# A change to a kernel

A Trainium2 kernel in raw Bass. Each change is traced through the code before it is run; then its result is given, and at the end why.

## The inputs

From the reference program:

~~~python
kernel_name = 'mk_dlrm_tower_d1_rec_r8_7ed6f2'
~~~

The reference program's inputs, by name, type and shape:

~~~text
r_dense_features: float32 [2048, 128]
ids: int32 [2048, 26]
tbl_0: float32 [1250, 128]
tbl_1: float32 [1250, 128]
tbl_2: float32 [1000, 128]
tbl_3: float32 [1250, 128]
tbl_4: float32 [125000, 128]
tbl_5: float32 [12500, 128]
tbl_6: float32 [1000, 128]
tbl_7: float32 [1000, 128]
tbl_8: float32 [1250, 128]
tbl_9: float32 [1250, 128]
tbl_10: float32 [12500, 128]
tbl_11: float32 [12500, 128]
tbl_12: float32 [1250, 128]
tbl_13: float32 [1000, 128]
tbl_14: float32 [1250, 128]
tbl_15: float32 [12500, 128]
tbl_16: float32 [1000, 128]
tbl_17: float32 [12500, 128]
tbl_18: float32 [1000, 128]
tbl_19: float32 [1250, 128]
tbl_20: float32 [12500, 128]
tbl_21: float32 [12500, 128]
tbl_22: float32 [12500, 128]
tbl_23: float32 [1250, 128]
tbl_24: float32 [1000, 128]
tbl_25: float32 [1250, 128]
W_top1: float32 [607, 512]
b_top1: float32 [512]
W_top2: float32 [512, 256]
b_top2: float32 [256]
W_top3: float32 [256, 1]
~~~

## The kernel

This version passes the check below.

~~~python
import concourse.bass as bass
from concourse import mybir
from contextlib import ExitStack
P = 128
BATCH = 2048
DIM = 128
FEATS = 27
SLOTS = 32
TILE = 128
TILES = 4
BLOCK = 2 * TILE
PAIR_ROWS = FEATS * (FEATS - 1) // 2
TURNS = BATCH // (TILES * TILE)
HID1, HID2 = 512, 256
SMALL = [2, 6, 7, 13, 16, 18, 24]
LARGE = [f for f in range(FEATS - 1) if f not in SMALL]
SMALL_ROWS = 1000
CHUNKS = 8
ROWS_P = SMALL_ROWS // CHUNKS
NS, NL = len(SMALL), len(LARGE)
GROUPS = [(0, 1, 3), (4, 1, 3), (9, 1, 4), (13, 2, 2), (16, 2, 3), (21, 1, 4), (26, 1, 1)]
NG = len(GROUPS)
COLS = FEATS - 1
QUADS = BLOCK // 4
QB = 4
GRAMS = QUADS // (2 * QB)
UNF = [list(range(f, min(f + 4, COLS))) for f in range(0, COLS, 4)]
K1 = [(k, min(P, PAIR_ROWS - k)) for k in range(0, PAIR_ROWS, P)]
M1, M2 = HID1 // P, HID2 // P
def pair_offset(f):
    return f * (FEATS - 1) - f * (f - 1) // 2
def dlrm_kernel(nc, dense, ids, ids_small, tables, w1, b1, w2, b2, w3, identity, row_numbers, out):
    fp32, f32r, i32 = mybir.dt.float32, mybir.dt.float32r, mybir.dt.int32
    ALU = mybir.AluOpType
    ACT = mybir.ActivationFunctionType
    dense_v = dense.rearrange("(r t p) d -> r t p d", t=TILES, p=TILE)
    ids_v = ids.rearrange("(r t p) f -> r t p f", t=TILES, p=TILE)
    ids_small_v = ids_small.rearrange("f (r h b) -> r h f b", h=2, b=BLOCK)
    ctx = ExitStack()
    with ctx:
        def sb(name, shape, dt=fp32):
            return ctx.enter_context(nc.sbuf_tensor(name, shape, dt))
        def pb(name, shape):
            return ctx.enter_context(nc.psum_tensor(name, shape, fp32))
        def sem(name):
            return ctx.enter_context(nc.semaphore(name))
        ident = sb("ident", [P, P])
        rownum = sb("rownum", [P, CHUNKS])
        idx = sb("idx", [P, TILES, FEATS - 1], i32)
        rows = sb("rows", [P, TILES, 1 + NL, DIM])
        X = sb("X", [P, BLOCK, SLOTS])
        dense_T = sb("dense_T", [P, 2, 4, QUADS])
        table_hi = sb("table_hi", [P, NS, CHUNKS, DIM], f32r)
        table_lo = sb("table_lo", [P, NS, CHUNKS, DIM], f32r)
        ids_b = sb("ids_b", [P, 2, NS, BLOCK], i32)
        onehot = sb("onehot", [P, 2, CHUNKS, BLOCK], f32r)
        grams = sb("grams", [P, QUADS, COLS])
        pairs = sb("pairs", [QUADS, 4, PAIR_ROWS])
        pairs_T = sb("pairs_T", [P, len(K1), 4, QUADS])
        h1 = sb("h1", [P, M1, BLOCK])
        h2 = sb("h2", [P, M2, BLOCK])
        y = sb("y", [1, TURNS, 2, QUADS, 4])
        w1d = sb("w1d", [P, 2, HID1])
        w1s = sb("w1s", [P, HID1])
        w1p = sb("w1p", [P, len(K1), HID1])
        w2_sb = sb("w2_sb", [P, M1, HID2])
        w3_sb = sb("w3_sb", [P, M2])
        b1_sb = sb("b1_sb", [P, M1])
        b2_sb = sb("b2_sb", [P, M2])
        raw = X[:, :, :].rearrange("p b s -> p (b s)")[:, 0:NS * CHUNKS * DIM].rearrange(
            "p (n c d) -> p n c d", n=NS, c=CHUNKS)
        pT = pb("pT", [P, 2, 512])
        pS = pb("pS", [P, 2, 512])
        pG = pb("pG", [P, 4, 512])
        s_idx = [sem(f"s_idx{t}") for t in range(TILES)]
        s_rows = [sem(f"s_rows{t}") for t in range(TILES)]
        s_dense = [sem(f"s_dense{t}") for t in range(TILES)]
        s_ids_b = [sem(f"s_ids_b{h}") for h in range(2)]
        s_raw = [sem(f"s_raw{n}") for n in range(NS)]
        s_const = sem("s_const")
        s_w = sem("s_w")
        s_out = sem("s_out")
        s_pool_gate = sem("s_pool_gate")
        s_pe_gate = sem("s_pe_gate")
        s_hi = sem("s_hi")
        s_lo = sem("s_lo")
        s_prep = sem("s_prep")
        s_tr = sem("s_tr")
        s_tr_dve = sem("s_tr_dve")
        s_tr_act = sem("s_tr_act")
        s_onehot = sem("s_onehot")
        s_sel = sem("s_sel")
        s_sel_out = sem("s_sel_out")
        s_gram = sem("s_gram")
        s_gram_dve = sem("s_gram_dve")
        s_gram_act = sem("s_gram_act")
        s_unf = sem("s_unf")
        s_unf_out = sem("s_unf_out")
        s_pt = sem("s_pt")
        s_pt_out = sem("s_pt_out")
        s_m1 = sem("s_m1")
        s_h1 = sem("s_h1")
        s_m2 = sem("s_m2")
        s_h2 = sem("s_h2")
        s_m3 = sem("s_m3")
        s_y = sem("s_y")
        NU, NK = len(UNF), len(K1)
        def nth(r, h, per_block, i):
            return r * (2 * per_block) + (h * per_block + i + 1)
        def tile_read(r, t):
            return (r - 1) * (TILES * NG) + (t + 1) * NG
        def turns(engine, turn):
            turn(0, True, False)
            with engine.Fori(1, TURNS - 1) as r:
                turn(r, False, False)
            turn(TURNS - 1, False, True)
        block = ctx.enter_context(nc.Block())
        @block.sync
        def _(sp):
            def load_idx(r, t):
                sp.dma_start(idx[:, t, :], ids_v[r, t]).then_inc(s_idx[t], 16)
            def load_dense(r, t):
                sp.dma_start(rows[:, t, 0, :], dense_v[r, t]).then_inc(s_dense[t], 16)
            def load_ids_b(r, h):
                sp.dma_start(ids_b[:, h], ids_small_v[r, h][None].broadcast_to([P, NS, BLOCK])).then_inc(
                    s_ids_b[h], 16)
            load_idx(0, 0)
            sp.dma_start(rownum[:, :], row_numbers).then_inc(s_const, 16)
            sp.dma_start(ident[:, :], identity).then_inc(s_const, 16)
            for t in range(1, TILES):
                load_idx(0, t)
            load_ids_b(0, 0)
            for n in range(NS):
                sp.dma_start(raw[0:ROWS_P, n], tables[SMALL[n]].rearrange("(p c) d -> p c d", c=CHUNKS)).then_inc(
                    s_raw[n], 16)
            for t in range(TILES):
                load_dense(0, t)
            load_ids_b(0, 1)
            sp.dma_start(w1d[:, 0, :], w1[0:P, :]).then_inc(s_w, 16)
            sp.dma_start(w1d[:, 1, :], w1[P + PAIR_ROWS:, :]).then_inc(s_w, 16)
            for i, (k, n) in enumerate(K1):
                sp.dma_start(w1p[0:n, i, :], w1[P + k:P + k + n, :]).then_inc(s_w, 16)
            sp.dma_start(w2_sb[:, :, :], w2.rearrange("(m p) n -> p m n", p=P)).then_inc(s_w, 16)
            sp.dma_start(w3_sb[:, :], w3).then_inc(s_w, 16)
            sp.dma_start(b1_sb[:, :], b1).then_inc(s_w, 16)
            sp.dma_start(b2_sb[:, :], b2).then_inc(s_w, 16)
            with sp.Fori(1, TURNS) as r:
                for h in range(2):
                    for t in (2 * h, 2 * h + 1):
                        sp.wait_ge(s_rows[t], r * (16 * NL))
                        load_idx(r, t)
                    sp.wait_ge(s_onehot, (r - 1) * (2 * NS) + (h + 1) * NS)
                    load_ids_b(r, h)
                    for t in (2 * h, 2 * h + 1):
                        sp.wait_ge(s_tr, tile_read(r, t))
                        load_dense(r, t)
            sp.wait_ge(s_y, 2 * TURNS)
            sp.dma_start(out.rearrange("b o -> o b"),
                         y[:, :, :, :, :].rearrange("p r h q s -> p (r h q s)")).then_inc(s_out, 16)
            sp.wait_ge(s_out, 16)
        @block.gpsimd
        def _(pool):
            def gather_turn(r, first, last):
                for t in range(TILES):
                    pool.wait_ge(s_idx[t], r * 16 + 16)
                    if not first:
                        pool.wait_ge(s_tr, tile_read(r, t))
                    pool.sem_inc(s_pool_gate, 1)
                    for i, f in enumerate(LARGE):
                        nc.gpsimd.indirect_dma_start(
                            out=rows[:, t, 1 + i, :], out_offset=None, in_=tables[f],
                            in_offset=bass.IndirectOffsetOnAxis(ap=idx[:, t, f:f + 1], axis=0),
                        ).then_inc(s_rows[t], 16)
            turns(pool, gather_turn)
        def tile_of_X(t):
            return X[:, (t % 2) * TILE:(t % 2 + 1) * TILE, :]
        def group_out(copy, t, i, bank):
            f0, step, n = GROUPS[i]
            src = pT[:, bank, 0:n * TILE].rearrange("p (f b) -> p f b", f=n)
            dst = tile_of_X(t)[:, :, f0:f0 + step * (n - 1) + 1:step].rearrange("p b f -> p f b")
            last = copy(dst, src)
            if i == 0:
                q0 = (t % 2) * (QUADS // 2)
                last = copy(dense_T[:, t // 2, :, q0:q0 + QUADS // 2],
                            pT[:, bank, 0:TILE].rearrange("p (q s) -> p s q", s=4))
            return last
        def groups_of(h, parity):
            for n in range(2 * NG):
                if n % 2 == parity:
                    yield 2 * h + n // NG, n % NG, n
        def gram_out(copy, k, bank):
            for s in range(4):
                q = slice(32 * s, 32 * s + 32)
                src = pG[q, 2 * bank:2 * bank + 2, 0:QB * 4 * COLS].rearrange(
                    "p b (q s f) -> p b q s f", q=QB, s=4)[:, :, :, s, :]
                dst = grams[q, 2 * QB * k:2 * QB * (k + 1), :].rearrange("p (b q) f -> p b q f", b=2)
                last = copy(dst, src)
            return last
        @block.scalar
        def _(act):
            def copy(dst, src):
                return nc.scalar.copy(dst, src)
            for n in range(NS):
                act.wait_ge(s_raw[n], 16)
                nc.scalar.copy(table_hi[0:ROWS_P, n], raw[0:ROWS_P, n]).then_inc(s_hi, 1)
            def select_out(r, h, n):
                act.wait_ge(s_sel, nth(r, h, NS, n))
                nc.scalar.copy(X[:, :, 1 + SMALL[n]], pS[:, (h * NS + n) % 2, 0:BLOCK]).then_inc(s_sel_out, 1)
            def pairs_T_out(r, h):
                for k, (_, n) in enumerate(K1):
                    act.wait_ge(s_pt, nth(r, h, NK, k))
                    nc.scalar.copy(pairs_T[0:n, k],
                                   pG[0:n, (NU + k) % 4, 0:BLOCK].rearrange("p (s q) -> p s q", s=4)).then_inc(
                        s_pt_out, 1)
            def h1_out(r, h):
                for m in range(M1):
                    act.wait_ge(s_m1, nth(r, h, M1, m))
                    nc.scalar.activation(h1[:, m, :], pG[:, (NU + NK + m) % 4, 0:BLOCK], ACT.Relu,
                                         bias=b1_sb[:, m:m + 1]).then_inc(s_h1, 1)
            def h2_out(r, h):
                for m in range(M2):
                    act.wait_ge(s_m2, nth(r, h, M2, m))
                    nc.scalar.activation(h2[:, m, :], pG[:, (NU + NK + M1 + m) % 4, 0:BLOCK], ACT.Relu,
                                         bias=b2_sb[:, m:m + 1]).then_inc(s_h2, 1)
            def y_out(r, h):
                act.wait_ge(s_m3, nth(r, h, 1, 0))
                nc.scalar.copy(y[:, r, h], pG[0:1, (NU + NK + M1 + M2) % 4, 0:BLOCK].rearrange(
                    "p (s q) -> p q s", s=4)).then_inc(s_y, 1)
            def finish(r, h, between):
                pairs_T_out(r, h)
                between(2)
                h1_out(r, h)
                between(4)
                h2_out(r, h)
                between(6)
                y_out(r, h)
            def turn(r, first, last):
                for h in range(2):
                    def selects(n0):
                        for n in range(n0, min(n0 + 2, NS)):
                            select_out(r, h, n)
                    if first and h == 0:
                        act.wait_ge(s_prep, 1)
                    selects(0)
                    if first and h == 0:
                        for n0 in (2, 4, 6):
                            selects(n0)
                        act.wait_ge(s_w, 16 * (6 + NK))
                    else:
                        finish(r if h else r - 1, 1 - h, selects)
                    for t, i, n in groups_of(h, 1):
                        act.wait_ge(s_tr, nth(r, h, 2 * NG, n))
                        group_out(copy, t, i, 1).then_inc(s_tr_act, 1)
                    for k in range(1, GRAMS, 2):
                        act.wait_ge(s_gram, nth(r, h, GRAMS, k))
                        gram_out(copy, k, 1).then_inc(s_gram_act, 1)
            turns(act, turn)
            finish(TURNS - 1, 1, lambda n0: None)
        @block.vector
        def _(dve):
            def copy(dst, src):
                return nc.vector.tensor_copy(dst, src)
            for n in range(NS):
                dve.wait_ge(s_hi, n + 1)
                nc.vector.tensor_tensor(table_lo[0:ROWS_P, n], raw[0:ROWS_P, n],
                                        table_hi[0:ROWS_P, n].bitcast(fp32), ALU.subtract).then_inc(s_lo, 1)
            dve.wait_ge(s_lo, NS)
            nc.vector.memset(X[:, :, FEATS:SLOTS], 0.0).then_inc(s_prep, 1)
            dve.wait_ge(s_w, 16 * (6 + NK))
            nc.vector.tensor_tensor(w1s[:, :], w1d[:, 0, :], w1d[:, 1, :], ALU.add).then_inc(s_prep, 1)
            dve.wait_ge(s_const, 32)
            def make_onehot(r, h, n):
                if n == 0:
                    dve.wait_ge(s_ids_b[h], r * 16 + 16)
                i = h * NS + n
                if not (isinstance(r, int) and r == 0 and i < 2):
                    dve.wait_ge(s_sel, r * (2 * NS) + (i - 1))
                for c in range(CHUNKS):
                    last = nc.vector.tensor_scalar(onehot[0:ROWS_P, i % 2, c, :], ids_b[0:ROWS_P, h, n, :],
                                                   rownum[0:ROWS_P, c:c + 1], None, ALU.is_equal)
                last.then_inc(s_onehot, 1)
            def unfold_out(r, h):
                for u, fs in enumerate(UNF):
                    dve.wait_ge(s_unf, nth(r, h, NU, u))
                    for j, f in enumerate(fs):
                        src = pG[0:QUADS, u % 4, j * P:(j + 1) * P].rearrange("q (s g) -> q s g", s=4)
                        n = FEATS - 1 - f
                        last = nc.vector.tensor_copy(pairs[:, :, pair_offset(f):pair_offset(f) + n],
                                                     src[:, :, f + 1:FEATS])
                    last.then_inc(s_unf_out, 1)
            def turn(r, first, last):
                for h in range(2):
                    if first and h == 0:
                        make_onehot(0, 0, 0)
                        make_onehot(0, 0, 1)
                    else:
                        unfold_out(r if h else r - 1, 1 - h)
                    for n in range(2, NS):
                        make_onehot(r, h, n)
                    for t, i, n in groups_of(h, 0):
                        dve.wait_ge(s_tr, nth(r, h, 2 * NG, n))
                        group_out(copy, t, i, 0).then_inc(s_tr_dve, 1)
                    for k in range(0, GRAMS, 2):
                        dve.wait_ge(s_gram, nth(r, h, GRAMS, k))
                        gram_out(copy, k, 0).then_inc(s_gram_dve, 1)
                    if not (last and h == 1):
                        for n in range(2):
                            make_onehot(r + h, 1 - h, n)
            turns(dve, turn)
            unfold_out(TURNS - 1, 1)
        @block.tensor
        def _(pe):
            def select(r, h, n):
                i = h * NS + n
                pe.wait_ge(s_onehot, nth(r, h, NS, n))
                if not (isinstance(r, int) and r == 0 and i < 2):
                    pe.wait_ge(s_sel_out, r * (2 * NS) + (i - 1))
                for part in (table_hi, table_lo):
                    for c in range(CHUNKS):
                        last = nc.tensor.matmul(pS[:, i % 2, 0:BLOCK], part[0:ROWS_P, n, c, :],
                                                onehot[0:ROWS_P, i % 2, c, :],
                                                start=part is table_hi and c == 0,
                                                stop=part is table_lo and c == CHUNKS - 1)
                last.then_inc(s_sel, 1)
            def transposes(r, h, t):
                pe.wait_ge(s_dense[t], r * 16 + 16)
                pe.wait_ge(s_rows[t], r * (16 * NL) + 16 * NL)
                slot = {0: 0}
                for j, f in enumerate(LARGE):
                    slot[1 + f] = 1 + j
                for i, (f0, step, cnt) in enumerate(GROUPS):
                    n = (t % 2) * NG + i
                    if not (isinstance(r, int) and r == 0 and h == 0 and n < 2):
                        pe.wait_ge(s_tr_act if n % 2 else s_tr_dve,
                                   r * (2 * NG) + (h * NG + n // 2))
                    for j in range(cnt):
                        last = nc.tensor.transpose(pT[:, n % 2, j * TILE:(j + 1) * TILE],
                                                   rows[:, t, slot[f0 + j * step], :], ident[:, :])
                    last.then_inc(s_tr, 1)
            def gram(r, h):
                pe.wait_ge(s_sel_out, nth(r, h, NS, NS - 1))
                pe.wait_ge(s_tr_dve, nth(r, h, NG, NG - 1))
                pe.wait_ge(s_tr_act, nth(r, h, NG, NG - 1))
                if not (isinstance(r, int) and r == 0 and h == 0):
                    pe.wait_ge(s_y, r * 2 + h)
                for k in range(GRAMS):
                    if not (isinstance(r, int) and r == 0 and h == 0 and k < 2):
                        pe.wait_ge(s_gram_act if k % 2 else s_gram_dve,
                                   r * GRAMS + (h * (GRAMS // 2) + k // 2))
                    for b in range(2):
                        for j in range(QB):
                            s0 = 4 * (2 * QB * k + QB * b + j)
                            last = nc.tensor.matmul(
                                pG[:, 2 * (k % 2) + b, j * 4 * COLS:(j + 1) * 4 * COLS],
                                X[:, s0:s0 + 4, :].rearrange("p b s -> p (b s)"),
                                X[:, s0:s0 + 4, 0:COLS], start=True, stop=True)
                    last.then_inc(s_gram, 1)
            def unfold(r, h):
                pe.wait_ge(s_gram_dve, r * GRAMS + (h + 1) * (GRAMS // 2))
                pe.wait_ge(s_gram_act, r * GRAMS + (h + 1) * (GRAMS // 2))
                pe.sem_inc(s_pe_gate, 1)
                for u, fs in enumerate(UNF):
                    if u >= 4:
                        pe.wait_ge(s_unf_out, nth(r, h, NU, u - 4))
                        pe.sem_inc(s_pe_gate, 1)
                    for j, f in enumerate(fs):
                        last = nc.tensor.transpose(pG[0:QUADS, u % 4, j * P:(j + 1) * P],
                                                   grams[:, :, f], ident[:, :])
                    last.then_inc(s_unf, 1)
            def pair_transposes(r, h):
                pe.wait_ge(s_unf_out, nth(r, h, NU, NU - 1))
                pe.sem_inc(s_pe_gate, 1)
                for k, (k0, n) in enumerate(K1):
                    for s in range(4):
                        last = nc.tensor.transpose(pG[0:n, (NU + k) % 4, s * QUADS:(s + 1) * QUADS],
                                                   pairs[:, s, k0:k0 + n], ident[0:QUADS, 0:QUADS])
                    last.then_inc(s_pt, 1)
            def layer1(r, h):
                pe.wait_ge(s_pt_out, nth(r, h, NK, NK - 1))
                for m in range(M1):
                    dst = pG[:, (NU + NK + m) % 4, 0:BLOCK]
                    cols = slice(m * P, (m + 1) * P)
                    nc.tensor.matmul(dst, w1s[:, cols], dense_T[:, h].rearrange("p s q -> p (s q)"),
                                     start=True, stop=False)
                    for k, (_, n) in enumerate(K1):
                        last = nc.tensor.matmul(dst, w1p[0:n, k, cols],
                                                pairs_T[0:n, k].rearrange("p s q -> p (s q)"),
                                                start=False, stop=k == NK - 1)
                    last.then_inc(s_m1, 1)
            def layer2(r, h):
                pe.wait_ge(s_h1, nth(r, h, M1, M1 - 1))
                for m in range(M2):
                    for k in range(M1):
                        last = nc.tensor.matmul(pG[:, (NU + NK + M1 + m) % 4, 0:BLOCK],
                                                w2_sb[:, k, m * P:(m + 1) * P], h1[:, k, :],
                                                start=k == 0, stop=k == M1 - 1)
                    last.then_inc(s_m2, 1)
            def layer3(r, h):
                pe.wait_ge(s_h2, nth(r, h, M2, M2 - 1))
                for k in range(M2):
                    last = nc.tensor.matmul(pG[0:1, (NU + NK + M1 + M2) % 4, 0:BLOCK], w3_sb[:, k:k + 1],
                                            h2[:, k, :], start=k == 0, stop=k == M2 - 1)
                last.then_inc(s_m3, 1)
            def finish(r, h, between):
                unfold(r, h)
                between(0)
                pair_transposes(r, h)
                between(2)
                layer1(r, h)
                between(4)
                layer2(r, h)
                between(6)
                layer3(r, h)
            def turn(r, first, last):
                for h in range(2):
                    def selects(n0):
                        for n in range(n0, min(n0 + 2, NS)):
                            select(r, h, n)
                    if first and h == 0:
                        pe.wait_ge(s_lo, NS)
                        pe.wait_ge(s_const, 32)
                        for n0 in (0, 2, 4, 6):
                            selects(n0)
                        pe.wait_ge(s_w, 16 * (6 + NK))
                        pe.wait_ge(s_prep, 2)
                    else:
                        finish(r if h else r - 1, 1 - h, selects)
                    for t in (2 * h, 2 * h + 1):
                        transposes(r, h, t)
                    gram(r, h)
            turns(pe, turn)
            finish(TURNS - 1, 1, lambda n0: None)
_TABLES = [f"tbl_{i}" for i in range(FEATS - 1)]
def kernel(**inputs):
    import numpy as _np
    import concourse.bacc as _bacc
    from concourse import mybir as _mybir
    from concourse.bass_utils import run_bass_kernel_spmd as _run
    nc = _bacc.Bacc("TRN2", target_bir_lowering=False, num_devices=1)
    arrays = {}
    def dram(name, a):
        a = _np.ascontiguousarray(a)
        arrays[f"in_{name}"] = a
        return nc.dram_tensor(f"in_{name}", a.shape, _mybir.dt.from_np(a.dtype), kind="ExternalInput").ap()
    def columns(name, a):
        return dram(name, _np.asarray(a).reshape(-1, P).T)
    ids = _np.asarray(inputs["ids"])
    out = nc.dram_tensor("out", (BATCH, 1), _mybir.dt.float32, kind="ExternalOutput").ap()
    dlrm_kernel(
        nc, dram("dense", inputs["r_dense_features"]), dram("ids", ids),
        dram("ids_small", ids[:, SMALL].T), [dram(n, inputs[n]) for n in _TABLES],
        dram("w1", inputs["W_top1"]), columns("b1", inputs["b_top1"]), dram("w2", inputs["W_top2"]),
        columns("b2", inputs["b_top2"]), columns("w3", inputs["W_top3"]),
        dram("identity", _np.eye(P, dtype=_np.float32)),
        dram("row_numbers", _np.arange(P * CHUNKS, dtype=_np.float32).reshape(P, CHUNKS)), out)
    r = _run(nc, [arrays], core_ids=[0])
    return r.results[0]["out"]
~~~

## The check

Each version is built for the chip and then run in the instruction-level simulator with its race detector on. The run must end, and the outputs must be finite and agree with the reference within bounds. A version can fail by a data race, a semaphore race, a deadlock, NaN or inf, wrong values, a read of memory that it has not written, or a refusal by the build. The simulator fills memory that was never written with NaN and refuses most reads of bytes that still belong to an earlier tile.

## Change 1, to the kernel above

~~~diff
--- before.py
+++ after.py
@@ -24,9 +24,20 @@
 QUADS = BLOCK // 4
 QB = 4
 GRAMS = QUADS // (2 * QB)
-UNF = [list(range(f, min(f + 4, COLS))) for f in range(0, COLS, 4)]
+GRAMS_DVE = [1, 5]
+GRAMS_ACT = [k for k in range(GRAMS) if k not in GRAMS_DVE]
+UNF = [list(range(f, min(f + 8, COLS))) for f in range(0, COLS, 8)]
+UNF_DVE, UNF_ACT = [0, 2], [1, 3]
 K1 = [(k, min(P, PAIR_ROWS - k)) for k in range(0, PAIR_ROWS, P)]
 M1, M2 = HID1 // P, HID2 // P
+TR_BANKS = [0, 1, 2, 3]
+SEL_BANKS = [2, 3]
+GRAM_BANKS = [4, 6, 0]
+UNF_BANKS = [4, 5, 6, 7]
+PT_BANKS = [4, 5, 6]
+M1_BANKS = [7, 4, 5, 6]
+M2_BANKS = [7, 4]
+M3_BANK = 5
 def pair_offset(f):
     return f * (FEATS - 1) - f * (f - 1) // 2
 def dlrm_kernel(nc, dense, ids, ids_small, tables, w1, b1, w2, b2, w3, identity, row_numbers, out):
@@ -52,7 +63,8 @@
         dense_T = sb("dense_T", [P, 2, 4, QUADS])
         table_hi = sb("table_hi", [P, NS, CHUNKS, DIM], f32r)
         table_lo = sb("table_lo", [P, NS, CHUNKS, DIM], f32r)
-        ids_b = sb("ids_b", [P, 2, NS, BLOCK], i32)
+        ids_i = sb("ids_i", [P, NS, BLOCK], i32)
+        ids_f = sb("ids_f", [P, NS, BLOCK])
         onehot = sb("onehot", [P, 2, CHUNKS, BLOCK], f32r)
         grams = sb("grams", [P, QUADS, COLS])
         pairs = sb("pairs", [QUADS, 4, PAIR_ROWS])
@@ -67,15 +79,17 @@
         w3_sb = sb("w3_sb", [P, M2])
         b1_sb = sb("b1_sb", [P, M1])
         b2_sb = sb("b2_sb", [P, M2])
-        raw = X[:, :, :].rearrange("p b s -> p (b s)")[:, 0:NS * CHUNKS * DIM].rearrange(
-            "p (n c d) -> p n c d", n=NS, c=CHUNKS)
-        pT = pb("pT", [P, 2, 512])
-        pS = pb("pS", [P, 2, 512])
-        pG = pb("pG", [P, 4, 512])
+        ROOM = TILES // 2 * (1 + NL) // CHUNKS
+        rows_23 = rows[:, 2:4].rearrange("p t f d -> p (t f d)")
+        raw = [rows_23[:, n * CHUNKS * DIM:(n + 1) * CHUNKS * DIM] for n in range(ROOM)]
+        raw += [grams[:, :, :].rearrange("p q f -> p (q f)")[:, 0:CHUNKS * DIM],
+                h1[:, :, :].rearrange("p m b -> p (m b)")]
+        raw = [x.rearrange("p (c d) -> p c d", c=CHUNKS) for x in raw]
+        ps = pb("ps", [P, 8, 512])
         s_idx = [sem(f"s_idx{t}") for t in range(TILES)]
         s_rows = [sem(f"s_rows{t}") for t in range(TILES)]
         s_dense = [sem(f"s_dense{t}") for t in range(TILES)]
-        s_ids_b = [sem(f"s_ids_b{h}") for h in range(2)]
+        s_ids_i = sem("s_ids_i")
         s_raw = [sem(f"s_raw{n}") for n in range(NS)]
         s_const = sem("s_const")
         s_w = sem("s_w")
@@ -88,6 +102,7 @@
         s_tr = sem("s_tr")
         s_tr_dve = sem("s_tr_dve")
         s_tr_act = sem("s_tr_act")
+        s_ids_f = sem("s_ids_f")
         s_onehot = sem("s_onehot")
         s_sel = sem("s_sel")
         s_sel_out = sem("s_sel_out")
@@ -95,7 +110,8 @@
         s_gram_dve = sem("s_gram_dve")
         s_gram_act = sem("s_gram_act")
         s_unf = sem("s_unf")
-        s_unf_out = sem("s_unf_out")
+        s_unf_dve = sem("s_unf_dve")
+        s_unf_act = sem("s_unf_act")
         s_pt = sem("s_pt")
         s_pt_out = sem("s_pt_out")
         s_m1 = sem("s_m1")
@@ -121,21 +137,21 @@
                 sp.dma_start(idx[:, t, :], ids_v[r, t]).then_inc(s_idx[t], 16)
             def load_dense(r, t):
                 sp.dma_start(rows[:, t, 0, :], dense_v[r, t]).then_inc(s_dense[t], 16)
-            def load_ids_b(r, h):
-                sp.dma_start(ids_b[:, h], ids_small_v[r, h][None].broadcast_to([P, NS, BLOCK])).then_inc(
-                    s_ids_b[h], 16)
+            def load_ids_i(r, h):
+                sp.dma_start(ids_i[:, :, :], ids_small_v[r, h][None].broadcast_to([P, NS, BLOCK])).then_inc(
+                    s_ids_i, 16)
             load_idx(0, 0)
             sp.dma_start(rownum[:, :], row_numbers).then_inc(s_const, 16)
+            load_ids_i(0, 0)
+            for n in range(NS):
+                sp.dma_start(raw[n][0:ROWS_P], tables[SMALL[n]].rearrange("(p c) d -> p c d", c=CHUNKS)).then_inc(
+                    s_raw[n], 16)
+            load_idx(0, 1)
             sp.dma_start(ident[:, :], identity).then_inc(s_const, 16)
-            for t in range(1, TILES):
+            load_dense(0, 0)
+            load_dense(0, 1)
+            for t in range(2, TILES):
                 load_idx(0, t)
-            load_ids_b(0, 0)
-            for n in range(NS):
-                sp.dma_start(raw[0:ROWS_P, n], tables[SMALL[n]].rearrange("(p c) d -> p c d", c=CHUNKS)).then_inc(
-                    s_raw[n], 16)
-            for t in range(TILES):
-                load_dense(0, t)
-            load_ids_b(0, 1)
             sp.dma_start(w1d[:, 0, :], w1[0:P, :]).then_inc(s_w, 16)
             sp.dma_start(w1d[:, 1, :], w1[P + PAIR_ROWS:, :]).then_inc(s_w, 16)
             for i, (k, n) in enumerate(K1):
@@ -144,16 +160,21 @@
             sp.dma_start(w3_sb[:, :], w3).then_inc(s_w, 16)
             sp.dma_start(b1_sb[:, :], b1).then_inc(s_w, 16)
             sp.dma_start(b2_sb[:, :], b2).then_inc(s_w, 16)
+            sp.wait_ge(s_ids_f, 1)
+            load_ids_i(0, 1)
+            sp.wait_ge(s_lo, ROOM)
+            load_dense(0, 2)
+            load_dense(0, 3)
             with sp.Fori(1, TURNS) as r:
                 for h in range(2):
                     for t in (2 * h, 2 * h + 1):
                         sp.wait_ge(s_rows[t], r * (16 * NL))
                         load_idx(r, t)
-                    sp.wait_ge(s_onehot, (r - 1) * (2 * NS) + (h + 1) * NS)
-                    load_ids_b(r, h)
                     for t in (2 * h, 2 * h + 1):
                         sp.wait_ge(s_tr, tile_read(r, t))
                         load_dense(r, t)
+                    sp.wait_ge(s_ids_f, r * 2 + h)
+                    load_ids_i(r, h)
             sp.wait_ge(s_y, 2 * TURNS)
             sp.dma_start(out.rearrange("b o -> o b"),
                          y[:, :, :, :, :].rearrange("p r h q s -> p (r h q s)")).then_inc(s_out, 16)
@@ -165,6 +186,8 @@
                     pool.wait_ge(s_idx[t], r * 16 + 16)
                     if not first:
                         pool.wait_ge(s_tr, tile_read(r, t))
+                    if first and t == 2:
+                        pool.wait_ge(s_lo, ROOM)
                     pool.sem_inc(s_pool_gate, 1)
                     for i, f in enumerate(LARGE):
                         nc.gpsimd.indirect_dma_start(
@@ -174,138 +197,167 @@
             turns(pool, gather_turn)
         def tile_of_X(t):
             return X[:, (t % 2) * TILE:(t % 2 + 1) * TILE, :]
-        def group_out(copy, t, i, bank):
-            f0, step, n = GROUPS[i]
-            src = pT[:, bank, 0:n * TILE].rearrange("p (f b) -> p f b", f=n)
-            dst = tile_of_X(t)[:, :, f0:f0 + step * (n - 1) + 1:step].rearrange("p b f -> p f b")
+        def group_out(copy, t, i, n):
+            f0, step, cnt = GROUPS[i]
+            bank = TR_BANKS[n % 4]
+            src = ps[:, bank, 0:cnt * TILE].rearrange("p (f b) -> p f b", f=cnt)
+            dst = tile_of_X(t)[:, :, f0:f0 + step * (cnt - 1) + 1:step].rearrange("p b f -> p f b")
             last = copy(dst, src)
             if i == 0:
                 q0 = (t % 2) * (QUADS // 2)
                 last = copy(dense_T[:, t // 2, :, q0:q0 + QUADS // 2],
-                            pT[:, bank, 0:TILE].rearrange("p (q s) -> p s q", s=4))
+                            ps[:, bank, 0:TILE].rearrange("p (q s) -> p s q", s=4))
             return last
-        def groups_of(h, parity):
-            for n in range(2 * NG):
+        def groups_of(h, half, parity):
+            for n in range(half * NG, (half + 1) * NG):
                 if n % 2 == parity:
-                    yield 2 * h + n // NG, n % NG, n
-        def gram_out(copy, k, bank):
+                    yield 2 * h + half, n % NG, n
+        def gram_out(copy, k):
+            bank = GRAM_BANKS[k % 3]
             for s in range(4):
                 q = slice(32 * s, 32 * s + 32)
-                src = pG[q, 2 * bank:2 * bank + 2, 0:QB * 4 * COLS].rearrange(
+                src = ps[q, bank:bank + 2, 0:QB * 4 * COLS].rearrange(
                     "p b (q s f) -> p b q s f", q=QB, s=4)[:, :, :, s, :]
                 dst = grams[q, 2 * QB * k:2 * QB * (k + 1), :].rearrange("p (b q) f -> p b q f", b=2)
                 last = copy(dst, src)
             return last
+        def unfold_group_out(copy, u):
+            for j, f in enumerate(UNF[u]):
+                half = slice((j % 2) * QUADS, (j % 2 + 1) * QUADS)
+                src = ps[half, UNF_BANKS[u], j // 2 * P:(j // 2 + 1) * P].rearrange("q (s g) -> q s g", s=4)
+                last = copy(pairs[:, :, pair_offset(f):pair_offset(f) + FEATS - 1 - f], src[:, :, f + 1:FEATS])
+            return last
+        def in_block_order(early, transposed, multiplied):
+            for step in ((transposed, 0), (multiplied, 0), (transposed, 1), (multiplied, 1)) if early else (
+                    (transposed, 0), (transposed, 1), (multiplied, 0), (multiplied, 1)):
+                step[0](step[1])
+        def is_early(first, last, h):
+            return (first and h == 0) or (last and h == 1)
         @block.scalar
         def _(act):
             def copy(dst, src):
                 return nc.scalar.copy(dst, src)
+            def ids_to_float(r, h):
+                act.wait_ge(s_ids_i, r * 32 + (16 * h + 16))
+                if not (isinstance(r, int) and r == 0 and h == 0):
+                    act.wait_ge(s_onehot, r * (2 * NS) + h * NS)
+                nc.scalar.copy(ids_f[:, :, :], ids_i[:, :, :]).then_inc(s_ids_f, 1)
+            ids_to_float(0, 0)
             for n in range(NS):
                 act.wait_ge(s_raw[n], 16)
-                nc.scalar.copy(table_hi[0:ROWS_P, n], raw[0:ROWS_P, n]).then_inc(s_hi, 1)
+                nc.scalar.copy(table_hi[0:ROWS_P, n], raw[n][0:ROWS_P]).then_inc(s_hi, 1)
             def select_out(r, h, n):
                 act.wait_ge(s_sel, nth(r, h, NS, n))
-                nc.scalar.copy(X[:, :, 1 + SMALL[n]], pS[:, (h * NS + n) % 2, 0:BLOCK]).then_inc(s_sel_out, 1)
+                nc.scalar.copy(X[:, :, 1 + SMALL[n]], ps[:, SEL_BANKS[(h * NS + n) % 2], 0:BLOCK]).then_inc(s_sel_out, 1)
             def pairs_T_out(r, h):
                 for k, (_, n) in enumerate(K1):
                     act.wait_ge(s_pt, nth(r, h, NK, k))
                     nc.scalar.copy(pairs_T[0:n, k],
-                                   pG[0:n, (NU + k) % 4, 0:BLOCK].rearrange("p (s q) -> p s q", s=4)).then_inc(
+                                   ps[0:n, PT_BANKS[k], 0:BLOCK].rearrange("p (s q) -> p s q", s=4)).then_inc(
                         s_pt_out, 1)
             def h1_out(r, h):
                 for m in range(M1):
                     act.wait_ge(s_m1, nth(r, h, M1, m))
-                    nc.scalar.activation(h1[:, m, :], pG[:, (NU + NK + m) % 4, 0:BLOCK], ACT.Relu,
+                    nc.scalar.activation(h1[:, m, :], ps[:, M1_BANKS[m], 0:BLOCK], ACT.Relu,
                                          bias=b1_sb[:, m:m + 1]).then_inc(s_h1, 1)
             def h2_out(r, h):
                 for m in range(M2):
                     act.wait_ge(s_m2, nth(r, h, M2, m))
-                    nc.scalar.activation(h2[:, m, :], pG[:, (NU + NK + M1 + m) % 4, 0:BLOCK], ACT.Relu,
+                    nc.scalar.activation(h2[:, m, :], ps[:, M2_BANKS[m], 0:BLOCK], ACT.Relu,
                                          bias=b2_sb[:, m:m + 1]).then_inc(s_h2, 1)
             def y_out(r, h):
                 act.wait_ge(s_m3, nth(r, h, 1, 0))
-                nc.scalar.copy(y[:, r, h], pG[0:1, (NU + NK + M1 + M2) % 4, 0:BLOCK].rearrange(
+                nc.scalar.copy(y[:, r, h], ps[0:1, M3_BANK, 0:BLOCK].rearrange(
                     "p (s q) -> p q s", s=4)).then_inc(s_y, 1)
+            def unfold_out(r, h):
+                for i, u in enumerate(UNF_ACT):
+                    act.wait_ge(s_unf, nth(r, h, NU, u))
+                    unfold_group_out(copy, u).then_inc(s_unf_act, 1)
             def finish(r, h, between):
+                between(0, 2)
+                unfold_out(r, h)
+                between(2, 4)
                 pairs_T_out(r, h)
-                between(2)
+                between(4, 5)
                 h1_out(r, h)
-                between(4)
+                between(5, 6)
                 h2_out(r, h)
-                between(6)
+                between(6, 7)
                 y_out(r, h)
             def turn(r, first, last):
                 for h in range(2):
-                    def selects(n0):
-                        for n in range(n0, min(n0 + 2, NS)):
+                    def selects(n0, n1):
+                        for n in range(n0, n1):
+                            if n == NS - 1 and not (last and h == 1):
+                                ids_to_float(r + h, 1 - h)
                             select_out(r, h, n)
                     if first and h == 0:
                         act.wait_ge(s_prep, 1)
-                    selects(0)
-                    if first and h == 0:
-                        for n0 in (2, 4, 6):
-                            selects(n0)
+                        selects(0, NS)
                         act.wait_ge(s_w, 16 * (6 + NK))
                     else:
                         finish(r if h else r - 1, 1 - h, selects)
-                    for t, i, n in groups_of(h, 1):
-                        act.wait_ge(s_tr, nth(r, h, 2 * NG, n))
-                        group_out(copy, t, i, 1).then_inc(s_tr_act, 1)
-                    for k in range(1, GRAMS, 2):
-                        act.wait_ge(s_gram, nth(r, h, GRAMS, k))
-                        gram_out(copy, k, 1).then_inc(s_gram_act, 1)
+                    def groups(half):
+                        for t, i, n in groups_of(h, half, 1):
+                            act.wait_ge(s_tr, nth(r, h, 2 * NG, n))
+                            group_out(copy, t, i, n).then_inc(s_tr_act, 1)
+                    def gram_tile(half):
+                        for k in GRAMS_ACT:
+                            if k // (GRAMS // 2) == half:
+                                act.wait_ge(s_gram, nth(r, h, GRAMS, k))
+                                gram_out(copy, k).then_inc(s_gram_act, 1)
+                    in_block_order(is_early(first, last, h), groups, gram_tile)
             turns(act, turn)
-            finish(TURNS - 1, 1, lambda n0: None)
+            finish(TURNS - 1, 1, lambda n0, n1: None)
         @block.vector
         def _(dve):
             def copy(dst, src):
                 return nc.vector.tensor_copy(dst, src)
-            for n in range(NS):
+            def split_table(n):
                 dve.wait_ge(s_hi, n + 1)
-                nc.vector.tensor_tensor(table_lo[0:ROWS_P, n], raw[0:ROWS_P, n],
+                nc.vector.tensor_tensor(table_lo[0:ROWS_P, n], raw[n][0:ROWS_P],
                                         table_hi[0:ROWS_P, n].bitcast(fp32), ALU.subtract).then_inc(s_lo, 1)
-            dve.wait_ge(s_lo, NS)
             nc.vector.memset(X[:, :, FEATS:SLOTS], 0.0).then_inc(s_prep, 1)
-            dve.wait_ge(s_w, 16 * (6 + NK))
-            nc.vector.tensor_tensor(w1s[:, :], w1d[:, 0, :], w1d[:, 1, :], ALU.add).then_inc(s_prep, 1)
             dve.wait_ge(s_const, 32)
             def make_onehot(r, h, n):
                 if n == 0:
-                    dve.wait_ge(s_ids_b[h], r * 16 + 16)
+                    dve.wait_ge(s_ids_f, r * 2 + (h + 1))
                 i = h * NS + n
                 if not (isinstance(r, int) and r == 0 and i < 2):
                     dve.wait_ge(s_sel, r * (2 * NS) + (i - 1))
                 for c in range(CHUNKS):
-                    last = nc.vector.tensor_scalar(onehot[0:ROWS_P, i % 2, c, :], ids_b[0:ROWS_P, h, n, :],
+                    last = nc.vector.tensor_scalar(onehot[0:ROWS_P, i % 2, c, :], ids_f[0:ROWS_P, n, :],
                                                    rownum[0:ROWS_P, c:c + 1], None, ALU.is_equal)
                 last.then_inc(s_onehot, 1)
             def unfold_out(r, h):
-                for u, fs in enumerate(UNF):
+                for u in UNF_DVE:
                     dve.wait_ge(s_unf, nth(r, h, NU, u))
-                    for j, f in enumerate(fs):
-                        src = pG[0:QUADS, u % 4, j * P:(j + 1) * P].rearrange("q (s g) -> q s g", s=4)
-                        n = FEATS - 1 - f
-                        last = nc.vector.tensor_copy(pairs[:, :, pair_offset(f):pair_offset(f) + n],
-                                                     src[:, :, f + 1:FEATS])
-                    last.then_inc(s_unf_out, 1)
+                    unfold_group_out(copy, u).then_inc(s_unf_dve, 1)
             def turn(r, first, last):
                 for h in range(2):
                     if first and h == 0:
-                        make_onehot(0, 0, 0)
-                        make_onehot(0, 0, 1)
+                        for n in range(NS):
+                            split_table(n)
+                            make_onehot(0, 0, n)
+                        dve.wait_ge(s_w, 16 * (6 + NK))
+                        nc.vector.tensor_tensor(w1s[:, :], w1d[:, 0, :], w1d[:, 1, :], ALU.add).then_inc(s_prep, 1)
                     else:
+                        make_onehot(r, h, 2)
                         unfold_out(r if h else r - 1, 1 - h)
-                    for n in range(2, NS):
-                        make_onehot(r, h, n)
-                    for t, i, n in groups_of(h, 0):
-                        dve.wait_ge(s_tr, nth(r, h, 2 * NG, n))
-                        group_out(copy, t, i, 0).then_inc(s_tr_dve, 1)
-                    for k in range(0, GRAMS, 2):
-                        dve.wait_ge(s_gram, nth(r, h, GRAMS, k))
-                        gram_out(copy, k, 0).then_inc(s_gram_dve, 1)
-                    if not (last and h == 1):
-                        for n in range(2):
-                            make_onehot(r + h, 1 - h, n)
+                        for n in range(3, NS):
+                            make_onehot(r, h, n)
+                    def groups(half):
+                        for t, i, n in groups_of(h, half, 0):
+                            dve.wait_ge(s_tr, nth(r, h, 2 * NG, n))
+                            group_out(copy, t, i, n).then_inc(s_tr_dve, 1)
+                    def gram_tile(half):
+                        if not (last and h == 1):
+                            make_onehot(r + h, 1 - h, half)
+                        for k in GRAMS_DVE:
+                            if k // (GRAMS // 2) == half:
+                                dve.wait_ge(s_gram, nth(r, h, GRAMS, k))
+                                gram_out(copy, k).then_inc(s_gram_dve, 1)
+                    in_block_order(is_early(first, last, h), groups, gram_tile)
             turns(dve, turn)
             unfold_out(TURNS - 1, 1)
         @block.tensor
@@ -317,12 +369,12 @@
                     pe.wait_ge(s_sel_out, r * (2 * NS) + (i - 1))
                 for part in (table_hi, table_lo):
                     for c in range(CHUNKS):
-                        last = nc.tensor.matmul(pS[:, i % 2, 0:BLOCK], part[0:ROWS_P, n, c, :],
+                        last = nc.tensor.matmul(ps[:, SEL_BANKS[i % 2], 0:BLOCK], part[0:ROWS_P, n, c, :],
                                                 onehot[0:ROWS_P, i % 2, c, :],
                                                 start=part is table_hi and c == 0,
                                                 stop=part is table_lo and c == CHUNKS - 1)
                 last.then_inc(s_sel, 1)
-            def transposes(r, h, t):
+            def transposes(r, h, t, early):
                 pe.wait_ge(s_dense[t], r * 16 + 16)
                 pe.wait_ge(s_rows[t], r * (16 * NL) + 16 * NL)
                 slot = {0: 0}
@@ -330,55 +382,63 @@
                     slot[1 + f] = 1 + j
                 for i, (f0, step, cnt) in enumerate(GROUPS):
                     n = (t % 2) * NG + i
-                    if not (isinstance(r, int) and r == 0 and h == 0 and n < 2):
+                    if early and n == NG:
+                        wait_gram_out(r, h, GRAMS // 2 - 2)
+                    if n == 2:
+                        pe.wait_ge(s_sel_out, nth(r, h, NS, NS - 1))
+                    if n >= 4:
                         pe.wait_ge(s_tr_act if n % 2 else s_tr_dve,
-                                   r * (2 * NG) + (h * NG + n // 2))
+                                   r * (2 * NG) + (h * NG + (n - 4) // 2 + 1))
                     for j in range(cnt):
-                        last = nc.tensor.transpose(pT[:, n % 2, j * TILE:(j + 1) * TILE],
+                        last = nc.tensor.transpose(ps[:, TR_BANKS[n % 4], j * TILE:(j + 1) * TILE],
                                                    rows[:, t, slot[f0 + j * step], :], ident[:, :])
                     last.then_inc(s_tr, 1)
-            def gram(r, h):
-                pe.wait_ge(s_sel_out, nth(r, h, NS, NS - 1))
-                pe.wait_ge(s_tr_dve, nth(r, h, NG, NG - 1))
-                pe.wait_ge(s_tr_act, nth(r, h, NG, NG - 1))
-                if not (isinstance(r, int) and r == 0 and h == 0):
+            def wait_gram_out(r, h, k):
+                if k in GRAMS_DVE:
+                    pe.wait_ge(s_gram_dve, nth(r, h, len(GRAMS_DVE), GRAMS_DVE.index(k)))
+                else:
+                    pe.wait_ge(s_gram_act, nth(r, h, len(GRAMS_ACT), GRAMS_ACT.index(k)))
+            def gram(r, h, half):
+                if half == 0:
+                    pe.wait_ge(s_sel_out, nth(r, h, NS, NS - 1))
+                pe.wait_ge(s_tr_dve, r * (2 * NG) + (h * NG + (NG * (half + 1) + 1) // 2))
+                pe.wait_ge(s_tr_act, r * (2 * NG) + (h * NG + NG * (half + 1) // 2))
+                if half == 0 and not (isinstance(r, int) and r == 0 and h == 0):
                     pe.wait_ge(s_y, r * 2 + h)
-                for k in range(GRAMS):
-                    if not (isinstance(r, int) and r == 0 and h == 0 and k < 2):
-                        pe.wait_ge(s_gram_act if k % 2 else s_gram_dve,
-                                   r * GRAMS + (h * (GRAMS // 2) + k // 2))
+                for k in range(half * GRAMS // 2, (half + 1) * GRAMS // 2):
+                    if k >= 3:
+                        wait_gram_out(r, h, k - 3)
                     for b in range(2):
                         for j in range(QB):
                             s0 = 4 * (2 * QB * k + QB * b + j)
                             last = nc.tensor.matmul(
-                                pG[:, 2 * (k % 2) + b, j * 4 * COLS:(j + 1) * 4 * COLS],
+                                ps[:, GRAM_BANKS[k % 3] + b, j * 4 * COLS:(j + 1) * 4 * COLS],
                                 X[:, s0:s0 + 4, :].rearrange("p b s -> p (b s)"),
                                 X[:, s0:s0 + 4, 0:COLS], start=True, stop=True)
                     last.then_inc(s_gram, 1)
             def unfold(r, h):
-                pe.wait_ge(s_gram_dve, r * GRAMS + (h + 1) * (GRAMS // 2))
-                pe.wait_ge(s_gram_act, r * GRAMS + (h + 1) * (GRAMS // 2))
+                wait_gram_out(r, h, GRAMS_DVE[-1])
+                wait_gram_out(r, h, GRAMS_ACT[-1])
                 pe.sem_inc(s_pe_gate, 1)
                 for u, fs in enumerate(UNF):
-                    if u >= 4:
-                        pe.wait_ge(s_unf_out, nth(r, h, NU, u - 4))
-                        pe.sem_inc(s_pe_gate, 1)
-                    for j, f in enumerate(fs):
-                        last = nc.tensor.transpose(pG[0:QUADS, u % 4, j * P:(j + 1) * P],
-                                                   grams[:, :, f], ident[:, :])
+                    for j in range(0, len(fs), 2):
+                        last = nc.tensor.transpose(
+                            ps[:, UNF_BANKS[u], j // 2 * P:(j // 2 + 1) * P],
+                            grams[:, :, fs[j]:fs[j] + 2].rearrange("p q f -> p f q"), ident[:, :])
                     last.then_inc(s_unf, 1)
             def pair_transposes(r, h):
-                pe.wait_ge(s_unf_out, nth(r, h, NU, NU - 1))
+                pe.wait_ge(s_unf_dve, nth(r, h, len(UNF_DVE), len(UNF_DVE) - 1))
+                pe.wait_ge(s_unf_act, nth(r, h, len(UNF_ACT), len(UNF_ACT) - 1))
                 pe.sem_inc(s_pe_gate, 1)
                 for k, (k0, n) in enumerate(K1):
                     for s in range(4):
-                        last = nc.tensor.transpose(pG[0:n, (NU + k) % 4, s * QUADS:(s + 1) * QUADS],
+                        last = nc.tensor.transpose(ps[0:n, PT_BANKS[k], s * QUADS:(s + 1) * QUADS],
                                                    pairs[:, s, k0:k0 + n], ident[0:QUADS, 0:QUADS])
                     last.then_inc(s_pt, 1)
             def layer1(r, h):
                 pe.wait_ge(s_pt_out, nth(r, h, NK, NK - 1))
                 for m in range(M1):
-                    dst = pG[:, (NU + NK + m) % 4, 0:BLOCK]
+                    dst = ps[:, M1_BANKS[m], 0:BLOCK]
                     cols = slice(m * P, (m + 1) * P)
                     nc.tensor.matmul(dst, w1s[:, cols], dense_T[:, h].rearrange("p s q -> p (s q)"),
                                      start=True, stop=False)
@@ -391,45 +451,48 @@
                 pe.wait_ge(s_h1, nth(r, h, M1, M1 - 1))
                 for m in range(M2):
                     for k in range(M1):
-                        last = nc.tensor.matmul(pG[:, (NU + NK + M1 + m) % 4, 0:BLOCK],
+                        last = nc.tensor.matmul(ps[:, M2_BANKS[m], 0:BLOCK],
                                                 w2_sb[:, k, m * P:(m + 1) * P], h1[:, k, :],
                                                 start=k == 0, stop=k == M1 - 1)
                     last.then_inc(s_m2, 1)
             def layer3(r, h):
                 pe.wait_ge(s_h2, nth(r, h, M2, M2 - 1))
                 for k in range(M2):
-                    last = nc.tensor.matmul(pG[0:1, (NU + NK + M1 + M2) % 4, 0:BLOCK], w3_sb[:, k:k + 1],
+                    last = nc.tensor.matmul(ps[0:1, M3_BANK, 0:BLOCK], w3_sb[:, k:k + 1],
                                             h2[:, k, :], start=k == 0, stop=k == M2 - 1)
                 last.then_inc(s_m3, 1)
             def finish(r, h, between):
+                between(0, 2)
                 unfold(r, h)
-                between(0)
+                between(2, 4)
                 pair_transposes(r, h)
-                between(2)
+                between(4, 5)
                 layer1(r, h)
-                between(4)
+                between(5, 6)
                 layer2(r, h)
-                between(6)
+                between(6, 7)
                 layer3(r, h)
             def turn(r, first, last):
                 for h in range(2):
-                    def selects(n0):
-                        for n in range(n0, min(n0 + 2, NS)):
+                    def selects(n0, n1):
+                        for n in range(n0, n1):
+                            if first and h == 0:
+                                pe.wait_ge(s_lo, n + 1)
                             select(r, h, n)
                     if first and h == 0:
-                        pe.wait_ge(s_lo, NS)
+                        selects(0, NS)
                         pe.wait_ge(s_const, 32)
-                        for n0 in (0, 2, 4, 6):
-                            selects(n0)
-                        pe.wait_ge(s_w, 16 * (6 + NK))
-                        pe.wait_ge(s_prep, 2)
+                        pe.wait_ge(s_prep, 1)
                     else:
+                        if first:
+                            pe.wait_ge(s_w, 16 * (6 + NK))
+                            pe.wait_ge(s_prep, 2)
                         finish(r if h else r - 1, 1 - h, selects)
-                    for t in (2 * h, 2 * h + 1):
-                        transposes(r, h, t)
-                    gram(r, h)
+                    in_block_order(is_early(first, last, h), lambda half: transposes(r, h, 2 * h + half,
+                                                                       is_early(first, last, h)),
+                                   lambda half: gram(r, h, half))
             turns(pe, turn)
-            finish(TURNS - 1, 1, lambda n0: None)
+            finish(TURNS - 1, 1, lambda n0, n1: None)
 _TABLES = [f"tbl_{i}" for i in range(FEATS - 1)]
 def kernel(**inputs):
     import numpy as _np
~~~

### Trace

1. Hunks in order.
- Constants: gram owners (DVE 1, 5; ACT 0, 2, 3, 4, 6, 7), UNF in eights, bank lists.
- SBUF: `ids_b` becomes `ids_i` plus `ids_f`; `raw` moves from X to rows tiles 2-3, grams and h1. PSUM: one `ps` of 8 banks.
- Semaphores: `s_ids_i`, `s_ids_f`, `s_unf_dve`, `s_unf_act`.
- SP: load order, `s_lo` wait before dense 2 and 3, ids reload. Pool: `s_lo` wait at t == 2.
- Helpers: `group_out` over 4 banks, `gram_out` over 3 bank pairs, `unfold_group_out`, `in_block_order`, `is_early`.
- ACT: ids conversion, part of the unfolding, new gram share. DVE: interleaved table split and one-hots, halves. PE: selects per table, transposes on 4 banks, grams in halves, paired unfold transposes.

2. Sizes. GRAMS = 64 / 8 = 8, NU = 4, NK = 3, NG = 7, NS = 7, TURNS = 4. The ids buffers take 2*7*256*4 = 14336 bytes before and after. PSUM holds 8 banks of 2 KiB per partition, and `ps` [P, 8, 512] fills exactly that.

3. Does each raw table fit? ROOM = 2*20//8 = 5, and rows_23 has 5120 floats for 5*1024. grams has 1664 floats and h1 has 1024, so all seven fit. Rows 2-3 are refilled by SP after `sp.wait_ge(s_lo, ROOM)` and by Pool after the same wait at t == 2. Writers of grams and h1 follow PE's seventh select, which waits `s_lo` 7. All three reuses are ordered.

4. Ids. SP's load (0,0) gives `s_ids_i` 16; ACT converts, `s_ids_f` 1; SP then loads (0,1), giving 32. ACT at n == 6 waits 32 and `s_onehot` 7. Could that hang? One-hot 6 waits `s_sel` 5, and select index 4 needs only `s_sel_out` 3, while ACT has already emptied 0..5. In the loop at r = 1, h = 0, SP waits `s_tr` 7 and 14, both from block (0,0), then `s_ids_f` 2. ACT needs that load at n == 6 of block (0,1), after those transposes. For (1,1), the tile waits are 21 and 28, from block (0,1), and the consumer is in (1,0). No cycle. The ids_i overwrite follows its conversion, and the ids_f overwrite follows all seven one-hots.

5. First DVE block: split_table(n) then make_onehot(0,0,n). One-hot 2 waits `s_sel` 1; select 0 needs `s_lo` 1 and `s_onehot` 1, both earlier on DVE. ACT's hi copies do not depend on selects. It proceeds.

6. Transposes. Banks are n % 4. n = 2 waits all selects out, since banks 2 and 3 are shared with them. n = 4 waits DVE count 1 (n = 0), n = 5 ACT 1, n = 7 ACT 2, n = 8 DVE 3, n = 12 DVE 5 (n = 8 out), n = 13 ACT 5 (n = 9 out). Within the transpose sequence each bank is reused after its reader.

7. Early block (0,0): order is transposes 0..6, grams 0..3, transposes 7..13, grams 4..7. gram half 0 waits DVE (7+1)//2 = 4 (n = 0, 2, 4, 6) and ACT 3 (n = 1, 3, 5), which is every group issued so far. Gram k = 2 then takes banks 0 and 1 with nothing pending. Before n = 7, PE waits gram 2 out. Grams 3, 4, 5, 6, 7 wait for 0, 1, 2, 3, 4, and half 1 waits 7 and 7 groups. This order holds.

8. Block (0,1): `is_early(True, False, 1)` is False, so the order is transposes 0..6, transposes 7..13, then gram half 0. Is the half 0 wait still enough? It asks for DVE h*NG + 4 = 11 and ACT 7 + 3 = 10. At that point n = 12 has been written to bank 0 and n = 13 to bank 1, and their readers bring DVE to 14 and ACT to 14. The waits inside transposes only reached DVE 7+5 = 12 and ACT 7+5 = 12.

9. PE goes on: k = 0 uses banks 4, 5; k = 1 uses 6, 7; k = 2 uses `GRAM_BANKS[2]` = 0, so banks 0 and 1. The bank wait is only `if k >= 3`, so k = 2 has none. The remaining candidates are `s_sel_out` (selects only) and `s_y` >= 1, which ACT raises in finish before its groups. Neither covers DVE's `group_out` of n = 12 (`ps[:, 0, 0:512]`) or ACT's of n = 13 (`ps[:, 1, 0:128]`).

10. Could queue order save it? PE is ordered with itself, while the readers are DVE and ACT. DVE still has to finish n = 10 and n = 12 while PE runs sixteen matmuls for k = 0 and 1. Nothing orders the write of gram 2 against those reads. By the Trainium skill's page on PSUM, two engines in one bank and quadrant at once is a collision that the hardware neither arbitrates nor stalls, and the read could also find gram values. The same pattern recurs in each later block except (3,1), which is early. Half 1's wait of 7 groups comes before k = 4, too late for k = 2.

11. Other banks. Unfold uses 4..7 after gram 5 and 7 out; ACT 7 implies its earlier grams, DVE 5 implies 1. PT banks 4, 5, 6 wait both unfold owners. Layer 1's bank 7 follows unfold group 3 out, and 4, 5, 6 follow `s_pt_out`. Layer 2 waits all h1, layer 3 bank 5 follows. The next gram waits `s_y`. All closed.

12. Paired unfold: the stationary operand has 2*64 = 128 columns, the output 128 partitions; odd features lie in partitions 64..127, and `half` picks them. Group 3 has two features. Pair columns stay the same. DVE's one-hot 2 before unfolding waits `s_sel` 8, given by select 7, which PE issues before unfold. No deadlock.

13. Weighing: one fault stands, gram k = 2 writing banks 0 and 1 in non-early blocks while the last two transpose groups may still be read. It is unordered on every schedule, first in block (0,1), and finite wrong values would only be its consequence. No build refusal, hang or unwritten read turned up ahead of it. The forecast is that the race detector stops it as a data race in PSUM.

Verdict before the run: it fails with a data race (chance of passing: 4 in 100).

### Result

The version was refused by the build.

~~~text
AssertionError: matmul: the stationary operand (lhsT) lowers to [[1664, 128], [1, 2], [26, 64]], which must be a [K, M] pattern with exactly one free dimension (got 3 dims including the partition dim); slice or rearrange lhsT so its free dims merge (the compiler back end: "RHS AP can only have one free dimension")
  line 129, in turns: turn(0, True, False)
  line 490, in turn: finish(r if h else r - 1, 1 - h, selects)
  line 466, in finish: unfold(r, h)
  line 425, in unfold: last = nc.tensor.transpose(
~~~

## Trying a fix

The message names `unfold`'s transpose: its stationary operand lowers to [[1664, 128], [1, 2], [26, 64]]. In `grams` [P, QUADS, COLS], adjacent features lie 1 element apart and quads 26 apart, so `rearrange("p q f -> p f q")` leaves free dims of 2 and 64 that cannot merge. The change's pairing of features set this off. The pair must be one run of 128; storing `grams` as [P, COLS, QUADS] gives f * 64 + q without an extra copy, and only `gram_out`'s destination must follow. The refusal also came before the race of steps 8 to 10 could show: gram 2 takes banks 0 and 1 without waiting for groups 12 and 13 in non-early blocks. It needs both full group counts there, but not in early blocks, where groups 7 to 13 come later and the wait would hang.

~~~diff
--- before.py
+++ after.py
@@ -67,5 +67,5 @@
         ids_f = sb("ids_f", [P, NS, BLOCK])
         onehot = sb("onehot", [P, 2, CHUNKS, BLOCK], f32r)
-        grams = sb("grams", [P, QUADS, COLS])
+        grams = sb("grams", [P, COLS, QUADS])
         pairs = sb("pairs", [QUADS, 4, PAIR_ROWS])
         pairs_T = sb("pairs_T", [P, len(K1), 4, QUADS])
@@ -219,5 +219,5 @@
                 src = ps[q, bank:bank + 2, 0:QB * 4 * COLS].rearrange(
                     "p b (q s f) -> p b q s f", q=QB, s=4)[:, :, :, s, :]
-                dst = grams[q, 2 * QB * k:2 * QB * (k + 1), :].rearrange("p (b q) f -> p b q f", b=2)
+                dst = grams[q, :, 2 * QB * k:2 * QB * (k + 1)].rearrange("p f (b q) -> p b q f", b=2)
                 last = copy(dst, src)
             return last
@@ -399,5 +399,5 @@
                 else:
                     pe.wait_ge(s_gram_act, nth(r, h, len(GRAMS_ACT), GRAMS_ACT.index(k)))
-            def gram(r, h, half):
+            def gram(r, h, half, early):
                 if half == 0:
                     pe.wait_ge(s_sel_out, nth(r, h, NS, NS - 1))
@@ -407,4 +407,7 @@
                     pe.wait_ge(s_y, r * 2 + h)
                 for k in range(half * GRAMS // 2, (half + 1) * GRAMS // 2):
+                    if k == 2 and not early:
+                        pe.wait_ge(s_tr_dve, nth(r, h, NG, NG - 1))
+                        pe.wait_ge(s_tr_act, nth(r, h, NG, NG - 1))
                     if k >= 3:
                         wait_gram_out(r, h, k - 3)
@@ -425,5 +428,5 @@
                         last = nc.tensor.transpose(
                             ps[:, UNF_BANKS[u], j // 2 * P:(j // 2 + 1) * P],
-                            grams[:, :, fs[j]:fs[j] + 2].rearrange("p q f -> p f q"), ident[:, :])
+                            grams[:, fs[j]:fs[j] + 2, :].rearrange("p f q -> p (f q)"), ident[:, :])
                     last.then_inc(s_unf, 1)
             def pair_transposes(r, h):
@@ -491,5 +494,5 @@
                     in_block_order(is_early(first, last, h), lambda half: transposes(r, h, 2 * h + half,
                                                                        is_early(first, last, h)),
-                                   lambda half: gram(r, h, half))
+                                   lambda half: gram(r, h, half, is_early(first, last, h)))
             turns(pe, turn)
             finish(TURNS - 1, 1, lambda n0, n1: None)
~~~

Each feature pair is now 128 adjacent floats, so the stationary operand has one free dimension, and partitions 64 to 127 still hold the odd feature. `grams` keeps 1664 floats, so the raw table still fits. In non-early blocks DVE and ACT empty all groups before their gram shares, so the new waits cannot hang. The main risk is another fault behind the refusal, perhaps in the copies from the upper 64 partitions; a pass is likelier. Chance of passing: 83 in 100.

The patched version passed the check.

The pass confirms that the build accepts the merged operand and that the results agree with the reference; the patched version was not run on a chip. The patch cures the refusal. The waits before gram 2 were not run alone, so the race is not proven by a run. They order gram 2 after the copies that read groups 12 and 13, the last groups that DVE and ACT empty in the block. The paired unfold stays.

## Why change 1 failed

The rule comes from the message: lhsT must be a [K, M] pattern with exactly one free dimension. Two free dimensions like those here, of 2 and 64 elements, merge only when the outer step equals the inner step times the inner count. Before the change `grams[:, :, f]` took one feature at a time, one free dimension of step 26 and count 64, so nothing had to merge.

On a chip. The build refuses this version, so no program exists and nothing reaches a chip.

The trace in hindsight. Step 12 went wrong. It counted the stationary operand as 2*64 = 128 columns and checked output partitions and halves, but never wrote out the steps of `rearrange("p q f -> p f q")`. The move away from the single-feature slice `grams[:, :, f]` was the cue. Step 13's claim that no build refusal turned up rested on that omission, and its forecast of a data race was not what stopped the run.

Steps 8 to 10 reason from the printed waits that gram k = 2 in non-early blocks is unordered with the readers of n = 12 and n = 13. That reading follows from the code, but the build stopped before the race detector could test it. The patched version has both waits under `if k == 2 and not early:`, so its pass does not show what the detector would have said without them.

To carry over. When a change packs several slices into one matmul or transpose stationary operand, write out its [step, count] pairs from the tensor's layout and check that all the free dimensions merge into one; the element count alone does not show it.
